# A change to a kernel

A Trainium2 kernel in Tile. Each change is traced through the code before it is run; then its result is given, and at the end why.

## The inputs

The reference program's inputs, by name, type and shape:

~~~text
L0_attn_x: float32 [4, 1024, 256]
L0_attn_w_qkv: float32 [768, 256]
L0_attn_w_proj: float32 [256, 256]
L0_attn_b_proj: float32 [256]
L0_attn_q_gamma: float32 [16]
L0_attn_q_beta: float32 [16]
L0_attn_k_gamma: float32 [16]
L0_attn_k_beta: float32 [16]
L0_ffn_w_gate: int32 [768, 256]
L0_ffn_w_up: int32 [768, 256]
L0_ffn_w_down: int32 [256, 768]
L1_attn_w_qkv: float32 [256, 768]
L1_attn_w_out: float32 [256, 256]
L1_attn_head_scales: float32 [8]
L1_ffn_norm_weight: float32 [256]
L1_ffn_router_weight: float32 [16, 256]
L1_ffn_router_bias: float32 [16]
L1_ffn_fc1_weight: float32 [12, 1024, 256]
L1_ffn_fc1_bias: float32 [12, 1024]
L1_ffn_fc2_weight: float32 [12, 256, 1024]
L1_ffn_fc2_bias: float32 [12, 256]
L1_ffn_constant_vectors: float32 [2, 256]
~~~

## The kernel

This version passes the check below. Parts that the changes do not touch are left out, as marked.

~~~python
from contextlib import ExitStack
import numpy as np
import concourse.bass as bass
import concourse.tile as tile
from concourse import mybir
from concourse._compat import with_exitstack
from concourse.masks import make_identity
F32 = mybir.dt.float32
BF16 = mybir.dt.bfloat16
I32 = mybir.dt.int32
AF = mybir.ActivationFunctionType
ALU = mybir.AluOpType
# ... lines 13 to 15 left out
P = 128
B, S, C = 4, 1024, 256
N = B * S
NT = N // P
TB = S // P
# ... lines 21 to 23 left out
FF1, E, EM, CAP = 1024, 16, 12, 512
ECH = CAP // P
NSLOT = EM * CAP
ROW = C + 4
NEG = -1.0e30
@with_exitstack
def postln_layers_kernel(ctx: ExitStack, tc: tile.TileContext, a: dict, out: bass.AP):
    nc = tc.nc
    const = ctx.enter_context(tc.tile_pool(name="const", bufs=1))
    dram = ctx.enter_context(tc.tile_pool(name="dram", bufs=1, space=DRAM))
    ident = const.tile([P, P], F32, name="ident")
    make_identity(nc, ident)
    mask_w = const.tile([P, 512], BF16, name="mask_w")
    nc.gpsimd.memset(mask_w, 0.0)
    nc.gpsimd.affine_select(
# ... lines 39 to 41 left out
        compare_op=ALU.is_ge,
        fill=NEG,
        base=0,
        channel_multiplier=1,
    )
    masked = const.tile([P, 512], BF16, name="masked")
    neg_half = const.tile([P, 1], F32, name="neg_half")
    nc.gpsimd.memset(neg_half, -0.5)
    ident_h = const.tile([P, P], BF16, name="ident_h")
    nc.vector.tensor_copy(ident_h, ident)
    ones_h = const.tile([P, P], BF16, name="ones_h")
    nc.gpsimd.memset(ones_h, 1.0)
    disp_d = dram.tile([NSLOT + 2 * N, ROW], F32, name="disp_d")
    acc_d = dram.tile([N + CAP, C], F32, name="acc_d")
    acc_rows = acc_d[0:N, :].rearrange("(p t) d -> p t d", t=NT)
    before = const.tile([P, P], F32, name="before")
    nc.gpsimd.memset(before, 1.0)
    nc.gpsimd.affine_select(
        out=before, in_=before, pattern=[[1, P]], compare_op=ALU.is_gt, fill=0.0, base=0, channel_multiplier=-1
    )
    ones = const.tile([P, P], F32, name="ones")
    nc.gpsimd.memset(ones, 1.0)
    eidx_i = const.tile([P, E], I32, name="eidx_i")
    nc.gpsimd.iota(eidx_i, pattern=[[1, E]], base=-E, channel_multiplier=0)
    eidx = const.tile([P, E], F32, name="eidx")
    nc.vector.tensor_copy(eidx, eidx_i)
    tok_i = const.tile([P, NT], I32, name="tok_i")
    nc.gpsimd.iota(tok_i, pattern=[[1, NT]], base=0, channel_multiplier=NT)
    none_f = const.tile([P, 2, NT], F32, name="none_f")
    for k in range(2):
        nc.vector.tensor_scalar_add(none_f[:, k], tok_i, float(NSLOT + k * N))
# ... lines 73 to 84 stand in the diff
        nc.gpsimd.tensor_scalar(rs, var, 1e-5, None, ALU.add)
        nc.gpsimd.tensor_tensor(rs, rs, neg_half.to_broadcast([P, n]), ALU.pow)
        return rs
    def normalise(x, mean, rs):
        nc.vector.tensor_scalar(x, x, mean, rs, ALU.subtract, ALU.mult)
    with ExitStack() as main:
        ps_s = main.enter_context(tc.tile_pool(name="ps_s", bufs=6, space=PSUM))
        ps_av = main.enter_context(tc.tile_pool(name="ps_av", bufs=1, space=PSUM))
        ps_m = main.enter_context(tc.tile_pool(name="ps_m", bufs=1, space=PSUM))
        wp = main.enter_context(tc.tile_pool(name="wp", bufs=1))
        act = main.enter_context(tc.tile_pool(name="act", bufs=1))
        only_first = ExitStack()
        fa = only_first.enter_context(tc.tile_pool(name="fa", bufs=1, side="right"))
        ordered = ExitStack()
# ... lines 99 to 101 left out
        def later(n, fn):
            due.append((now_at[0] + n, fn))
        def tick():
            now_at[0] += 1
            run = [f for at, f in due if at <= now_at[0]]
# ... lines 107 to 112 left out
        def bank(name, big):
            if big:
                return ps_s.tile([P, 512], F32, tag="s", name=name)
            return ps_m.tile([P, 512], F32, tag="m", name=name)
        def load_xin(b, j, name):
            t = fa.tile([P, 2, 256], F32, tag="xin", bufs=2, name=f"xin{name}_{b}_{j}")
            lo = b * S + j * 256
            nc.sync.dma_start(t, a["xT"][:, lo : lo + 256].rearrange("(c p) n -> p c n", p=P))
            return t
        w0 = fa.tile([P, 2, 3 * C], F32, name="w0")
# ... lines 123 to 133 left out
        cosT = fa.tile([P, TB, D0], F32, tag="tmp", bufs=1, name="cosT")
        nc.scalar.dma_start(cosT, a["cos"].rearrange("(t p) d -> p t d", p=P))
        sinT = act.tile([P, TB, D0], F32, tag="q1", bufs=G1, name="sinT")
# ... lines 137 to 142 left out
        wsum0 = act.tile([P, 2, 16], F32, tag="hT", bufs=1, name="wsum0")
        def centre(pr):
            w4 = w0[:, :, pr * 256 : (pr + 1) * 256].rearrange("p c (h d) -> p c h d", h=16)
            nc.vector.tensor_reduce(wsum0, w4, AX.X, ALU.add)
            nc.vector.tensor_scalar_mul(wsum0, wsum0, -1.0 / D0)
            nc.vector.tensor_tensor(w4, w4, wsum0.unsqueeze(3).to_broadcast([P, 2, 16, D0]), ALU.add)
# ... lines 149 to 151 left out
        gc, gs, bt = [], [], []
        for s in range(2):
            k = float(D0) ** -0.5 if s == 0 else 1.0
            c_, s_, b_ = [fa.tile([P, TB, D0], F32, name=f"rope_{n}_{s}") for n in ("gc", "gs", "bt")]
            x_ = fa.tile([P, TB, D0], F32, tag="tmpz", bufs=1, name=f"rope_x_{s}")
            for dst, vec, m in ((c_, gam, k * D0**0.5), (b_, bet, k)):
                nc.vector.tensor_tensor(dst, cosT, vec[:, s : s + 1, :].to_broadcast([P, TB, D0]), ALU.mult)
                nc.vector.tensor_scalar_mul(dst, dst, m)
            for dst, vec, m in ((s_, gam, k * D0**0.5), (x_, bet, k)):
                for to, of in swaps:
                    nc.vector.tensor_tensor(
                        dst[:, :, to], sinT[:, :, to], vec[:, s : s + 1, of].to_broadcast([P, TB, half]), ALU.mult
                    )
                nc.vector.tensor_scalar_mul(dst, dst, m)
            nc.vector.tensor_tensor(b_, b_, x_, ALU.add)
            gc.append(c_)
            gs.append(s_)
            bt.append(b_)
        tokq = []
        for i in range(2):
            tok = fa.tile([P, TB, 4, 32], F32, name=f"tokq_{i}")
            nc.gpsimd.memset(tok, 0.0)
            tokq.append(tok)
        tokk = fa.tile([P, TB, 4, 32], F32, name="tokk")
        nc.gpsimd.memset(tokk, 0.0)
        nc.gpsimd.memset(tokk[:, :, :, 16:17], 1.0)
        va0 = fa.tile([P, TB, H0, 32], F32, name="va0")
# ... lines 179 to 182 left out
        def project_qk(pr):
            b = 0
            xr = fa.tile([P, TB, 2, 8, D0], F32, tag="xr", bufs=1, name=f"xr_{b}_{pr}")
            ss = fa.tile([P, TB, 2, 8], F32, tag="ss", bufs=1, name=f"ss_{b}_{pr}")
            heads[b, pr] = (xr, ss)
            flat = ss.rearrange("p t s h -> p (t s h)")
            def roots(lo, hi):
                r = flat[:, lo:hi]
# ... lines 191 to 193 left out
            def piece(j, big):
                ps = bank(f"qk0_{b}_{pr}_{j}", big)
# ... lines 196 to 206 left out
                nc.scalar.copy(xr[:, 2 * j : 2 * j + 2].rearrange("p t s h d -> p (t s h d)"), ps)
                def sums():
                    nc.vector.tensor_reduce(
                        flat[:, j * 32 : (j + 1) * 32], sq.rearrange("p (h d) -> p h d", d=D0), AX.X, ALU.add
                    )
                if pr:
                    later(1, sums)
                    if j == 3:
                        later(2, lambda: roots(0, 128))
                else:
                    sums()
# ... lines 218 to 220 left out
        def project_v(b):
            def piece(j, big):
                xin = load_xin(b, j, "v") if b else xin0[j]
                ps = bank(f"v0_{b}_{j}", big)
# ... lines 225 to 233 left out
                nc.scalar.copy(va0[:, 2 * j : 2 * j + 2, :, 0:D0], ps.rearrange("p (t h d) -> p t h d", t=2, h=H0))
            return [lambda big, j=j: piece(j, big) for j in range(4)]
        qk_d, ss_d, v_d = {}, {}, {}
        for b in range(1, B):
            v_d[b] = dram.tile([P, TB * C], F32, name=f"v_d{b}")
            for pr in range(2):
                qk_d[b, pr] = dram.tile([P, TB * 256], F32, name=f"qk_d{b}{pr}")
                ss_d[b, pr] = dram.tile([P, TB * 16], F32, name=f"ss_d{b}{pr}")
# ... lines 242 to 246 left out
        def stash_qk(b, pr):
            kept = {}
            def piece(j, i, big):
                if (j, i) == (0, 0):
                    kept["x"] = act.tile([P, TB * 256], F32, tag="va1", bufs=1, name=f"xs_{b}_{pr}")
# ... lines 252 to 285 left out
        def load_heads(b, pr):
# ... lines 287 to 289 left out
            flat = ss.rearrange("p t s h -> p (t s h)")
# ... lines 291 to 307 left out
        class Maxima:
            def __init__(self, b, g, engines=None):
# ... lines 310 to 338 left out
                def steps():
# ... lines 340 to 350 left out
            def turn(self, s, u, big=False, name=""):
                pt = bank(f"pt{s}_{self.b}_{self.g}_{u}{name}", big)
                src = tokk if s else self.tok
# ... lines 354 to 373 left out
        class Attend:
# ... lines 375 to 405 left out
            def unload(self, qb, big=False):
                pt = bank(f"pto_{self.b}_{self.g}_{qb}", big)
# ... lines 408 to 420 left out
        xs = {}
        def load_x(b, t):
            x = act.tile([P, C], F32, tag="x", bufs=2 * TB, name=f"x_{b}_{t}")
            nc.sync.dma_start(x, a["x"][(b * TB + t) * P : (b * TB + t + 1) * P, :])
            xs[b, t] = x
            later(4, lambda x=x: nc.gpsimd.tensor_tensor(x, x, b0p, ALU.add))
        def wait(big):
            pass
        mvs, rrs, open_rows = {}, {}, set()
        def add_residual(b, t, ps, name):
            if t % 2 == 0:
                mvs[b] = act.tile([P, 2, 2], F32, tag="mv", bufs=4, name=f"mv_{name}_{b}_{t}")
            x, mv = xs[b, t], mvs[b]
            nc.vector.tensor_tensor(x, ps, x, ALU.add)
            st = act.tile([P, 6], F32, tag="bnst", bufs=4, name=f"st_{name}_{b}_{t}")
            nc.vector.bn_stats(st, x)
            nc.vector.bn_aggr(mv[:, t % 2], st)
            if t % 2:
                key = (b, t // 2)
                def root():
                    rs = inv_std(act, mv[:, :, 1], 2, f"{name}_{b}_{t}")
                    if name == "a1":
                        if t == 1:
                            rrs[b] = act.tile([P, TB], F32, tag="rr", bufs=2, name=f"rr_{b}")
                        rr = rrs[b][:, t - 1 : t + 1]
                        nc.gpsimd.tensor_tensor(rr, rs, rs, ALU.mult)
                        nc.gpsimd.tensor_tensor(rr, rr, mv[:, :, 1], ALU.mult)
                        inv_std(act, rr, 2, f"rms_{b}_{t}", rr)
                    def rows():
                        for i in range(2):
                            normalise(xs[b, t - 1 + i], mv[:, i, 0:1], rs[:, i : i + 1])
                        open_rows.discard(key)
                    later(1, rows)
                open_rows.add(key)
                later(1, root)
        def project_out(b, j, oT, w, name, big):
            ps = bank(f"pp{name}_{b}_{j}", big)
# ... lines 458 to 464 left out
        def out_project0(b):
            oTs = {}
            def turn(h, c, big):
                if c == 0:
                    oTs[h] = act.tile([P, 2, 512], F32, tag="hT", bufs=1, name=f"oTa0_{b}_{h}")
                pt = bank(f"pta0_{b}_{h}_{c}", big)
                for i in range(4):
                    nc.tensor.transpose(
                        pt[:, i * P : (i + 1) * P], oq0[b][:, 4 * h + i, c * P : (c + 1) * P], ident
                    )
                nc.scalar.copy(oTs[h][:, c, :], pt)
# ... lines 476 to 490 left out
        def turn_x(b, j, name, big):
            assert (b, j) not in open_rows
            d = act.tile([P, 2, 256], F32, tag="xT", bufs=2, name=f"xT{name}_{b}_{j}")
            pt = bank(f"ptx{name}_{b}_{j}", big)
            for c in range(2):
                for i in range(2):
                    o = (2 * c + i) * P
                    nc.tensor.transpose(pt[:, o : o + P], xs[b, 2 * j + i][:, c * P : (c + 1) * P], ident)
            nc.scalar.copy(d.rearrange("p c n -> p (c n)"), pt)
            return d
        def ffn0(b):
            xT, hT = {}, {}
            def turn(j, big):
                xT[j] = turn_x(b, j, "f", big)
            def gate_up(j, f, big):
                if f == 0:
                    hT[j] = act.tile([P, FF0 // P, 256], F32, tag="hT", bufs=1, name=f"hT_{b}_{j}")
                ps = bank(f"gu_{b}_{j}_{f}", big)
                for i, w in enumerate((wg, wu)):
# ... lines 510 to 519 left out
                nc.vector.scalar_tensor_tensor(sg, sg, 1.0, ps[:, 0:256], ALU.add, ALU.mult)
                nc.vector.tensor_tensor(hT[j][:, f, :], ps[:, 256:512], sg, ALU.mult)
            def down(j, i, big):
                dn = bank(f"dn_{b}_{j}_{i}", big)
                for f in range(FF0 // P):
                    nc.tensor.matmul(
                        dn[:, :C],
                        hT[j][:, f, i * P : (i + 1) * P],
# ... lines 528 to 531 left out
                add_residual(b, 2 * j + i, dn[:, :C], "f")
            out = [lambda big: turn(0, big)]
            for j in range(4):
                out += [lambda big, j=j, f=f: gate_up(j, f, big) for f in range(FF0 // P)]
                if j < 3:
                    out.append(lambda big, j=j: turn(j + 1, big))
# ... lines 538 to 540 left out
        def late_tile(b, shape, dt, tag, bufs, name):
            if b < B - 2:
                return act.tile(shape, dt, tag=tag, bufs=1, name=name)
            return tail.tile(shape, dt, tag=tag, bufs=bufs, name=name)
        def route(b):
# ... lines 546 to 548 left out
            def logits(j, big):
                if j == 0:
                    lgs[b] = act.tile([P, TB, E], F32, tag="lg", bufs=1, name=f"lg_{b}")
                pl = bank(f"pl_{b}_{j}", big)
                for i in range(2):
                    for c in range(2):
                        nc.tensor.matmul(
                            pl[:, i * E : (i + 1) * E],
# ... lines 557 to 561 left out
                routed.add((b, j))
                for i in range(2):
                    t = 2 * j + i
                    nc.vector.scalar_tensor_tensor(
                        lgs[b][:, t, :], pl[:, i * E : (i + 1) * E], rrs[b][:, t : t + 1], rb, ALU.mult, ALU.add
                    )
            tu, lo = [[lambda big, j=j, f=f: f(j, big) for j in range(4)] for f in (turn, logits)]
            return tu, lo
        def dispatch(b, big, part=None):
            n = TB if part is None else TB // 2
            first = 0 if part is None else part * n
            name = f"{b}" if part is None else f"{b}{'ab'[part]}"
            v = {}
            def small(key, w=n, dt=F32):
                v[key] = act.tile([P, w], dt, tag=f"v_{key}", bufs=1, name=f"{key}_{name}")
                return v[key]
            def over_e(t):
                return t.unsqueeze(2).to_broadcast([P, n, E])
            def logits():
                return lgs[b][:, first : first + n, :]
            eidx_b = eidx.unsqueeze(1).to_broadcast([P, n, E])
            rows = slice(b * TB + first, b * TB + first + n)
            def choose(k):
                assert (b, (first + n) // 2 - 1) in routed
                lg = logits()
                if k == 0:
# ... lines 588 to 594 stand in the diff
                nc.vector.tensor_tensor(o, lg, over_e(g), ALU.is_equal)
                nc.vector.tensor_tensor(o, o, eidx_b, ALU.mult)
                nc.vector.tensor_reduce(i, o, AX.X, ALU.min)
                nc.vector.tensor_tensor(o, eidx_b, over_e(i), ALU.is_equal)
                if k == 0:
                    nc.vector.scalar_tensor_tensor(lg, o, NEG, lg, ALU.mult, ALU.add)
                else:
                    nc.vector.tensor_tensor(v["w"][:, 1], g, v["g"][:, 0], ALU.subtract)
                    nc.vector.memset(v["w"][:, 0], 1.0)
                    nc.scalar.activation(v["w"][:, 1], v["w"][:, 1], AF.Exp)
            def queue():
                both, cum = v["both"], v["cum"]
                nc.vector.tensor_tensor(both, v["oh", 0], v["oh", 1], ALU.add)
# ... lines 608 to 651 stand in the diff
                    v["cv"] = fa.tile([P, 2, C], F32, tag="xin", bufs=2, name=f"cv_{name}")
                else:
# ... lines 654 to 665 stand in the diff
                    ins = nc.gpsimd.indirect_dma_start(
                        out=disp_d,
                        out_offset=bass.IndirectOffsetOnAxis(ap=v["si"][:, k, t : t + 1], axis=0),
                        in_=v["st", t // 2][:, t % 2, :],
                        in_offset=None,
                    )
# ... lines 672 to 700 stand in the diff
            def turn(j, big):
                if j == 0:
                    for g in range(G1):
                        qTs[b, g] = act.tile([P, S], F32, tag="q1", bufs=G1, name=f"qT1_{b}_{g}")
                        kTs[b, g] = act.tile([P, S], F32, tag="k1", bufs=G1, name=f"kT1_{b}_{g}")
                    va1[b] = act.tile([P, TB, C], F32, tag="va1", bufs=1, name=f"va1_{b}")
                xT[j] = turn_x(b, j, "a", big)
            def piece(j, s, big):
                ps = bank(f"p1_{b}_{j}_{s}", big)
                for i in range(2):
                    for c in range(2):
                        if s == 2:
                            lhs, rhs = xT[j][:, c, i * P : (i + 1) * P], w1v[:, c, :]
                        else:
                            lhs, rhs = (w1qf, w1k)[s][:, c, i * P : (i + 1) * P], xT[j][:, c, :]
                        nc.tensor.matmul(ps[:, i * 256 : (i + 1) * 256], lhs, rhs, start=c == 0, stop=c == 1)
                if s == 2:
                    nc.scalar.copy(va1[b][:, 2 * j : 2 * j + 2, :].rearrange("p t c -> p (t c)"), ps)
                else:
                    for g in range(G1):
                        to = (qTs, kTs)[s][b, g][:, j * 256 : (j + 1) * 256]
                        nc.scalar.copy(to, ps[:, g * 256 : (g + 1) * 256])
            out = []
            for j in range(4):
                out.append(lambda big, j=j: turn(j, big))
# ... lines 726 to 728 left out
        class Maxima1:
            def __init__(self, b, g):
                self.b, self.g = b, g
                self.part = act.tile([P, TB, 2, 4], F32, tag="part", bufs=3, name=f"part1_{b}_{g}")
                self.nmT = act.tile([P, S], BF16, tag="nmT", bufs=2, name=f"nmT_{b}_{g}")
            def unit(self, t, u):
# ... lines 735 to 747 left out
                for h in range(4):
                    part = self.part[:, t, u, h : h + 1]
                    if diag:
                        nc.vector.tensor_tensor_reduce(
                            masked[:, :n], scs[h][:, :n], mask_w[:, 512 - n :], -1.0, -NEG, ALU.add, ALU.min, part
# ... lines 753 to 755 left out
            def split(self, u):
# ... lines 757 to 760 left out
                for k in range(3):
                    nc.vector.tensor_copy(nm3[:, :, :, k], m)
                    if k < 2:
                        nc.vector.tensor_tensor(m, m, nm3[:, :, :, k], ALU.subtract)
            def turn(self, u):
                pt = ps_s.tile([P, S], BF16, tag="s", name=f"ptm_{self.b}_{self.g}_{u}")
                for i in range(4):
                    nc.tensor.transpose(
                        pt[:, i * P : (i + 1) * P], nm3[:, i].rearrange("p h d -> p (h d)"), ident_h
                    )
                nc.vector.tensor_copy(self.nmT[:, u * 512 : (u + 1) * 512], pt[:, :512])
        class Attend1:
            def __init__(self, m, oT):
                self.m, self.oT, self.b, self.g, self.pes = m, oT, m.b, m.g, {}
            def scores(self, i):
# ... lines 776 to 791 left out
                for hp in range(2):
# ... lines 793 to 795 left out
                    if kt >= 4 * qb:
                        d = pe[:, :, off : off + P]
                        nc.gpsimd.affine_select(
# ... lines 799 to 801 left out
                            compare_op=ALU.is_ge,
                            fill=0.0,
                            base=0,
                            channel_multiplier=-1,
                        )
                    pes.append(pe)
                self.pes[i] = pes
            def values(self, i):
# ... lines 810 to 816 left out
                for k, av in enumerate(self.av):
                    for h in range(4):
                        o = 32 * (4 * self.g + h)
                        nc.tensor.matmul(
                            av[32 * h : 32 * h + 32, off:],
                            ones[:, :32] if k else va1[self.b][:, kt, o : o + 32],
# ... lines 823 to 826 left out
                if kt == 4 * qb + 3:
# ... lines 828 to 831 left out
                    nc.scalar.copy(rc, self.av[1])
                    nc.scalar.copy(vs, self.av[0])
                    def divide(k):
# ... lines 835 to 837 left out
                        nc.gpsimd.tensor_tensor(to, vs[:, q], rc[:, q], ALU.mult)
# ... lines 839 to 841 left out
        oq0, oT1, ends = {}, {}, {}
        def first_units(b):
            oq0[b] = act.tile([P, TB, C], F32, tag="oq", bufs=2, name=f"oq0_{b}")
            last = None
            for g in range(G0):
                n = 4 * b + g
                at = Attend(groups[n], oq0[b])
                mx = groups.get(n + 1)
                for i in range(16):
                    for hp in range(2):
                        then = []
                        for j in range(2):
                            if mx is not None:
                                then += [at.head(i, 2 * hp + j), mx.head(i, 2 * (1 - hp) + j)]
                            elif hp == 0:
                                then += [at.head(i, 2 * j), at.head(i, 2 * j + 1)]
                        for fn in then:
                            fn()
                        if hp == 0:
                            if i > 0:
                                at.values(i - 1)
# ... lines 863 to 889 left out
        def second_units(b):
            oT1[b] = act.tile([P, G1, S], F32, tag="oq", bufs=2, name=f"oT1_{b}")
            mx = [Maxima1(b, g) for g in range(G1)]
            at = [Attend1(m, oT1[b]) for m in mx]
# ... lines 894 to 924 left out
        def weave(units, n, pieces, big, mid=(), at=0, side=(), side_at=0, rate=1):
            mid, side = list(mid), list(side)
            done, total = 0, len(pieces) + len(mid)
            for u, _ in enumerate(units):
# ... lines 929 to 932 left out
                if u >= at and mid:
# ... lines 934 to 943 left out
            for step in side:
                step()
                tick()
        def straight(pieces):
            for k, piece in enumerate(pieces):
# ... lines 949 to 963 left out
        b0p = wp.tile([P, C], F32, name="b0p")
        nc.sync.dma_start(b0p, a["b0p"].partition_broadcast(P))
        w0p = wp.tile([P, 2, C], F32, name="w0p")
        nc.sync.dma_start(w0p, a["w0p"].rearrange("(c p) f -> p c f", p=P))
        def dequant(src, name, n, scale):
            w = wp.tile([P, n, 2 * FF0 // n], F32, name=name)
            parts = []
            def load():
                wi = act.tile([P, n, 2 * FF0 // n], I32, tag="hT", bufs=1, name=f"{name}_i")
                nc.sync.dma_start(wi, a[src].rearrange("(c p) f -> p c f", p=P))
                parts.append(wi.rearrange("p c f -> p (c f)"))
# ... lines 975 to 983 left out
        w1k = wp.tile([P, 2, C], F32, name="w1k")
        nc.sync.dma_start(w1k, a["w1k"].rearrange("(c p) f -> p c f", p=P))
        w1v = wp.tile([P, 2, C], F32, name="w1v")
        nc.sync.dma_start(w1v, a["w1v"].rearrange("(c p) f -> p c f", p=P))
        w1o = wp.tile([P, 2, C], F32, name="w1o")
# ... lines 989 to 996 left out
        def geometric(c):
            if c == 0:
                nc.vector.tensor_tensor(dhs, dirs, hsc.unsqueeze(2).to_broadcast([P, H1, 3]), ALU.mult)
            nc.vector.tensor_tensor(wdir, w1q[:, c, :, 0:3], dirs, ALU.mult)
            nc.vector.tensor_reduce(wsum, wdir, AX.X, ALU.add)
            nc.vector.tensor_tensor(wdir, dhs, wsum.unsqueeze(2).to_broadcast([P, H1, 3]), ALU.mult)
            nc.vector.tensor_scalar_mul(w1q[:, c], w1q[:, c], float(D1) ** -0.5)
            nc.vector.tensor_tensor(w1q[:, c, :, 0:3], w1q[:, c, :, 0:3], wdir, ALU.add)
        wr = wp.tile([P, 2, E], F32, name="wr")
        nc.sync.dma_start(wr, a["wr"].rearrange("(c p) e -> p c e", p=P))
        rb = wp.tile([P, E], F32, name="rb")
# ... lines 1008 to 1010 left out
        nw = wp.tile([P, C], F32, name="nw")
        nc.sync.dma_start(nw, a["nw"].partition_broadcast(P))
        def router():
            nc.vector.tensor_tensor(wr, wr, nwc.unsqueeze(2).to_broadcast([P, 2, E]), ALU.mult)
        empty = {}
        def empty_slots(e):
            if e < 0:
                empty["z"] = z = act.tile([P, ECH, ROW], F32, tag="hT", bufs=1, name="empty")
                nc.gpsimd.memset(z, 0.0)
                none = act.tile([P, ECH], I32, tag="v_none", bufs=1, name="none")
                nc.gpsimd.iota(none, pattern=[[P, ECH]], base=N, channel_multiplier=1)
                nc.gpsimd.tensor_copy(z[:, :, ROW - 1].bitcast(I32), none)
            elif e < EM:
                to = disp_d[e * CAP : (e + 1) * CAP, :].rearrange("(c p) d -> p c d", p=P)
                nc.scalar.dma_start(to, empty["z"])
            else:
                rest = acc_d[N : N + CAP, :].rearrange("(c p) d -> p c d", p=P)
                based.append(nc.sync.dma_start(rest, empty["z"][:, :, 0:C]).ins)
        stash = []
        for b in range(1, B):
# ... lines 1031 to 1033 left out
        for k, i in enumerate((0, 2, 4, 6, 1, 3, 5, 7, *range(8, 16))):
# ... lines 1035 to 1053 left out
        prep = [lambda t=t: load_x(0, t) for t in range(TB)] + [lambda: geometric(0), lambda: geometric(1), router]
        prep += [lambda: empty_slots(-1)] + [lambda: None] * 3 + [lambda e=e: empty_slots(e) for e in range(EM + 1)]
        wg, steps = dequant("wg", "wg", 2, 1.0 / 127.0)
        prep += steps
        wu, steps = dequant("wu", "wu", 2, 0.5 / 127.0)
        prep += steps
        wd, steps = dequant("wd", "wd", 6, 1.0 / 127.0)
        prep += steps
        def first_end(b):
            return [lambda big: ends[b](big)] + out_project0(b)
        def second_end(b):
            tu, lo = route(b)
            out = [wait] * 3 + out_project1(b) + [wait, tu[0], wait]
            return out + [lo[0], tu[1], wait, lo[1], tu[2], wait, lo[2], tu[3], wait, lo[3]]
# ... lines 1068 to 1073 left out
        for t in range(TB):
            load_x(1, t)
        weave(first_units(1), 64, project_v(1) + first_end(0) + ffn0(0) + project1(0), False, [lambda big: load_heads(2, 0)], 30)
        for b in (1, 2):
            ffn = ffn0(b)
            ends_b = first_end(b)
            weave(
                second_units(b - 1),
                29,
                ends_b[:1] + load_v(b + 1) + [lambda big, b=b: load_heads(b + 1, 1)] + ends_b[1:] + ffn[:cut],
                True,
            )
            weave(
                first_units(b + 1),
                64,
                second_end(b - 1) + ffn[cut:] + project1(b),
                False,
# ... lines 1091 to 1097 stand in the diff
        tail = ctx.enter_context(tc.tile_pool(name="tail", bufs=1, side="right"))
        def load_expert(e, engine):
            f1 = mw.tile([P, 2, FF1], F32, tag="f1", bufs=2, name=f"f1_{e}")
            nc.sync.dma_start(f1, a["fc1"][e].rearrange("(c p) f -> p c f", p=P))
            f2 = mw.tile([P, FF1 // P, C], F32, tag="f2", bufs=2, name=f"f2_{e}")
            engine.dma_start(f2, a["fc2"][e].rearrange("(c p) f -> p c f", p=P))
            return f1, f2
        loaded = [load_expert(e, nc.sync) for e in range(2)]
        cvs = tail.tile([P, 2, C], F32, name="cvs")
        nc.sync.dma_start(cvs.rearrange("p k c -> p (k c)"), a["cv"].partition_broadcast(P))
        b1 = mw.tile([P, EM, FF1 // P], F32, name="b1")
        nc.sync.dma_start(b1.rearrange("p e f -> p (e f)"), a["b1"])
        b2 = mw.tile([P, EM, C], F32, name="b2")
        nc.sync.dma_start(b2.rearrange("p e c -> p (e c)"), a["b2"].partition_broadcast(P))
        weave(second_units(2), 29, first_end(3) + ffn0(3), True)
# ... lines 1113 to 1120 stand in the diff
            [proj[10], proj[11]],
            [proj[12], tu2[0]],
            [proj[13], proj[14]],
            [proj[15], lo2[0]],
            [tu2[1]],
            [lo2[1]],
            [tu2[2]],
            [lo2[2]],
            [tu2[3]],
# ... lines 1130 to 1148 stand in the diff
                fn()
        for _ in range(3):
            tick()
        out3[2](True)
        tick()
        out3[3](True)
        tick()
        tu[2](True)
        tick()
        lo[2](True)
# ... lines 1159 to 1205 stand in the diff
                for c in range(2):
                    nc.tensor.matmul(
                        ph[:, i * CAP : (i + 1) * CAP],
                        f1[:, c, (f + i) * P : (f + i + 1) * P],
                        dmT[:, c, :],
                        start=c == 0,
                        stop=c == 1,
                    )
            for i in range(2):
                nc.scalar.activation(
                    hT[:, f + i, :], ph[:, i * CAP : (i + 1) * CAP], AF.Gelu, bias=b1[:, e, f + i : f + i + 1]
                )
        yo = mo.tile([P, ECH, C], F32, tag="yo", bufs=2, name=f"yo_{e}")
        added.append([])
        for c in range(ECH):
            py = ps_av.tile([P, 512], F32, tag="av", name=f"py_{e}_{c}")
            for f in range(FF1 // P):
                nc.tensor.matmul(py[:, :C], hT[:, f, c * P : (c + 1) * P], f2[:, f, :], start=f == 0, stop=f == FF1 // P - 1)
            nc.vector.tensor_tensor(yo[:, c, :], py[:, :C], b2[:, e, :], ALU.add)
            nc.vector.tensor_scalar_mul(yo[:, c, :], yo[:, c, :], w[:, c : c + 1])
            ins = nc.gpsimd.indirect_dma_start(
                out=acc_d,
                out_offset=bass.IndirectOffsetOnAxis(ap=dm[:, c, C + 3 : C + 4].bitcast(I32), axis=0),
                in_=yo[:, c, :],
                in_offset=None,
                compute_op=ALU.add,
            )
            for other in added[e + 1]:
                tc.declare_no_dep(ins.ins, other, reason="different rows")
            for other in added[e] if e else based:
                tc.add_manual_dep(ins.ins, other.name, must, reason="the same rows")
            added[e + 1].append(ins.ins)
        if e + 2 < EM:
            loaded.append(load_expert(e + 2, nc.scalar))
    GRP = 4
    xo = []
    for t0 in range(0, NT, GRP):
        x = mo.tile([P, GRP, C], F32, tag="xo", bufs=NT // GRP, name=f"xo_{t0}")
        ins = nc.sync.dma_start(x, acc_rows[:, t0 : t0 + GRP, :])
        for other in added[EM]:
            tc.add_manual_dep(ins.ins, other.name, must, reason="all experts' rows")
        xo.append(x)
    done = []
    def finish(x, mv, rs, sh, t0):
        last = t0 + GRP == NT
        for t in range(GRP):
# ... lines 1252 to 1255 left out
            if t % 2 and last:
                lo = t0 + t - 1
                eng = nc.sync if t == 1 else nc.scalar
                eng.dma_start(out[lo * P : (lo + 2) * P, :].rearrange("(t p) d -> p t d", p=P), x[:, t - 1 : t + 1])
        if not last:
            nc.sync.dma_start(out[t0 * P : (t0 + GRP) * P, :].rearrange("(t p) d -> p t d", p=P), x)
    for k, x in enumerate(xo):
        t0 = k * GRP
        mv = mo.tile([P, GRP, 2], F32, tag="mvo", bufs=4, name=f"mvo_{t0}")
        for t in range(GRP):
            st = mo.tile([P, 6], F32, tag="bnst", bufs=4, name=f"st_o_{t0 + t}")
            nc.vector.bn_stats(st, x[:, t])
            nc.vector.bn_aggr(mv[:, t], st)
        rs = inv_std(mo, mv[:, :, 1], GRP, f"o_{t0}")
        sh = mo.tile([P, GRP], F32, tag="sho", bufs=4, name=f"sho_{t0}")
        nc.gpsimd.tensor_scalar(sh, mv[:, :, 0], -1.0, None, ALU.mult)
        nc.gpsimd.tensor_tensor(sh, sh, rs, ALU.mult)
        done.append((x, mv, rs, sh, t0))
# ... lines 1274 to 1276 left out
def _arrays(i):
    f = np.float32
    x = np.asarray(i["L0_attn_x"]).reshape(N, C)
# ... lines 1280 to 1287 left out
    w0 = np.concatenate([w0[:, k : k + C // 2] for k in (0, C, C // 2, C + C // 2)] + [w0[:, 2 * C :]], 1)
    arrays = {
# ... lines 1290 to 1301 left out
        "w1q": w1[:, :C],
        "w1k": w1[:, C : 2 * C],
        "w1v": w1[:, 2 * C :],
# ... lines 1305 to 1307 left out
        "nw": np.asarray(i["L1_ffn_norm_weight"]),
# ... lines 1309 to 1312 left out
        "b1": np.asarray(i["L1_ffn_fc1_bias"]).reshape(EM, FF1 // P, P).transpose(2, 0, 1).reshape(P, -1),
        "fc2": np.asarray(i["L1_ffn_fc2_weight"]).transpose(0, 2, 1),
        "b2": np.asarray(i["L1_ffn_fc2_bias"]).reshape(-1),
        "cv": np.asarray(i["L1_ffn_constant_vectors"]).reshape(-1),
    }
    return {k: np.ascontiguousarray(v) for k, v in arrays.items()}
def kernel(**inputs):
# ... lines 1320 to 1327 left out
    out = nc.dram_tensor("out_0", (N, C), F32, kind="ExternalOutput").ap()
# ... lines 1329 to 1331 left out
    return r.results[0]["out_0"].reshape(B, S, C)
~~~

## The check

Each version is built for the chip and then run in the instruction-level simulator with its race detector on. The run must end, and the outputs must be finite and agree with the reference within bounds. A version can fail by a data race, a semaphore race, a deadlock, NaN or inf, wrong values, a read of memory that it has not written, or a refusal by the build. The simulator fills memory that was never written with NaN and refuses most reads of bytes that still belong to an earlier tile. Tile gives a tile its slot at its first write; tiles of one tag take their slots in the order in which the code first writes them, while other ready work may be reordered; a deadlock over slots is found when the kernel is built.

## Change 1, to the kernel above

~~~diff
--- before.py
+++ after.py
@@ -73,12 +73,13 @@
     count = const.tile([P, E], F32, name="count")
     nc.gpsimd.memset(count, 0.0)
     spacer = const.tile([P, 1], F32, name="spacer")
-    def transpose_to(dst, src, pool, name):
+    spacer2 = const.tile([P, 1], F32, name="spacer2")
+    def transpose_to(dst, src, pool, name, copy):
         n = dst.shape[1]
         pt = pool.tile([P, 512], F32, tag="m", name=name)
         for i in range(n):
             nc.tensor.transpose(pt[:, i * P : (i + 1) * P], src(i), ident)
-        nc.any.tensor_copy(dst, pt[:, : n * P].rearrange("p (n q) -> p n q", n=n))
+        copy(dst, pt[:, : n * P].rearrange("p (n q) -> p n q", n=n))
     def inv_std(work, var, n, name, rs=None):
         if rs is None:
             rs = work.tile([P, n], F32, tag="rstd", bufs=4, name=f"rs_{name}")
@@ -588,7 +589,7 @@
                     t = late_tile(b, [P, 2, ROW], F32, "xn", 12, f"oh_{name}").rearrange("p i d -> p (i d)")
                     for i, key in enumerate((("oh", 0), ("oh", 1), "both", "cum")):
                         v[key] = t[:, i * n * E : (i + 1) * n * E].rearrange("p (t e) -> p t e", t=n)
-                    for key in ("g", "ei", "pk", "keep", "w", "step"):
+                    for key in ("g", "ei", "pk", "keep", "w", "step", "at"):
                         v[key] = act.tile([P, 2, n], F32, tag=f"v_{key}", bufs=1, name=f"{key}_{name}")
                 g, i, o = v["g"][:, k], v["ei"][:, k], v["oh", k]
                 nc.vector.tensor_reduce(g, lg, AX.X, ALU.max)
@@ -608,44 +609,47 @@
                 nc.vector.tensor_copy(cum[:, 0], count)
                 for t in range(n):
                     nc.vector.tensor_tensor(cum[:, t + 1] if t + 1 < n else count, cum[:, t], both[:, t], ALU.add)
+            def prepare():
+                ei, none = v["ei"], none_f[:, :, rows]
+                nc.vector.tensor_scalar(v["step"], ei, -float(EM), None, ALU.is_ge)
+                nc.vector.tensor_scalar(v["at"], ei, float(CAP), float(NSLOT), ALU.mult, ALU.add)
+                nc.vector.tensor_tensor(v["at"], v["at"], none, ALU.subtract)
+                v["meta"] = meta = act.tile([P, n, 4], F32, tag="v_meta", bufs=1, name=f"meta_{name}")
+                nc.vector.tensor_copy(meta[:, :, 0], ei[:, 0])
+                nc.vector.tensor_copy(meta[:, :, 3].bitcast(I32), tok_i[:, rows])
             def positions():
-                flat = v["both"].rearrange("p t e -> p (t e)")
-                pos = bank(f"pos_{name}", big)[:, : n * E]
-                nc.tensor.matmul(pos, before, flat, start=True, stop=False)
+                v["pos"] = pos = bank(f"pos_{name}", big)[:, : n * E]
+                nc.tensor.matmul(pos, before, v["both"].rearrange("p t e -> p (t e)"), start=True, stop=False)
                 nc.tensor.matmul(pos, ones, v["cum"].rearrange("p t e -> p (t e)"), start=False, stop=True)
-                nc.vector.tensor_copy(flat, pos)
             def slots():
-                pk, keep, w, ei, step = [v[key] for key in ("pk", "keep", "w", "ei", "step")]
+                pk, keep, w = v["pk"], v["keep"], v["w"]
+                none = none_f[:, :, rows]
+                nc.vector.tensor_copy(v["both"].rearrange("p t e -> p (t e)"), v["pos"])
                 for k, scr in enumerate((logits(), v["cum"])):
                     nc.vector.tensor_tensor(scr, v["both"], v["oh", k], ALU.mult)
                     nc.vector.tensor_reduce(pk[:, k], scr, AX.X, ALU.add)
-                none = none_f[:, :, rows]
                 nc.vector.tensor_scalar(keep, pk, float(CAP), None, ALU.is_lt)
                 nc.vector.tensor_tensor(w, w, keep, ALU.mult)
-                nc.vector.tensor_scalar(step, ei, -float(EM), None, ALU.is_ge)
-                nc.vector.tensor_tensor(keep, keep, step, ALU.mult)
-                nc.vector.scalar_tensor_tensor(pk, ei, float(CAP), pk, ALU.mult, ALU.add)
-                nc.vector.scalar_tensor_tensor(pk, pk, float(NSLOT), none, ALU.add, ALU.subtract)
+                nc.vector.tensor_tensor(keep, keep, v["step"], ALU.mult)
+                nc.vector.tensor_tensor(pk, pk, v["at"], ALU.add)
                 nc.vector.tensor_tensor(pk, pk, keep, ALU.mult)
                 v["si"] = si = act.tile([P, 2, n], I32, tag="v_si", bufs=2, name=f"si_{name}")
                 nc.vector.tensor_tensor(si, pk, none, ALU.add)
             def weights():
-                gs, gz, w = small("gs"), small("gz"), v["w"]
+                gs, gz, w, meta = small("gs"), small("gz"), v["w"], v["meta"]
                 nc.vector.tensor_tensor(gs, w[:, 0], w[:, 1], ALU.add)
                 nc.vector.tensor_scalar(gz, gs, 0.0, None, ALU.is_le)
                 nc.vector.tensor_tensor(gs, gs, gz, ALU.add)
                 nc.vector.reciprocal(gs, gs)
                 nc.vector.tensor_tensor(w, w, gs.unsqueeze(1).to_broadcast([P, 2, n]), ALU.mult)
-                v["meta"] = meta = act.tile([P, n, 4], F32, tag="v_meta", bufs=1, name=f"meta_{name}")
-                nc.vector.tensor_copy(meta[:, :, 0], v["ei"][:, 0])
                 nc.vector.tensor_tensor(meta[:, :, 1], w[:, 0], w[:, 1], ALU.subtract)
                 nc.vector.tensor_copy(meta[:, :, 2], w[:, 1])
-                nc.vector.tensor_copy(meta[:, :, 3].bitcast(I32), tok_i[:, rows])
+            def shares():
                 v["we"] = we = act.tile([P, n, 3], F32, tag="v_we", bufs=3, name=f"we_{name}")
                 wo = v["oh", 1][:, :, 1:4]
                 for k, t in enumerate((we, wo)):
                     nc.vector.tensor_tensor(
-                        t, v["oh", k][:, :, 1:4], w[:, k].unsqueeze(2).to_broadcast([P, n, 3]), ALU.mult
+                        t, v["oh", k][:, :, 1:4], v["w"][:, k].unsqueeze(2).to_broadcast([P, n, 3]), ALU.mult
                     )
                 nc.vector.tensor_tensor(we, we, wo, ALU.add)
                 if b < B - 2:
@@ -654,12 +658,17 @@
                     v["cv"] = cvs
                     return
                 nc.sync.dma_start(v["cv"].rearrange("p k c -> p (k c)"), a["cv"].partition_broadcast(P))
-            def stage(i):
-                v["st", i] = st = late_tile(b, [P, 2, ROW], F32, "xn", 12, f"row_{name}_{i}")
-                nc.vector.tensor_copy(st[:, :, C:ROW], v["meta"][:, 2 * i : 2 * i + 2, :])
-                for t in (2 * i, 2 * i + 1):
-                    r, u = st[:, t % 2, :], first + t
-                    nc.vector.scalar_tensor_tensor(r[:, 0:C], xs[b, u], rrs[b][:, u : u + 1], nw, ALU.mult, ALU.mult)
+            def staged(i):
+                if ("st", i) not in v:
+                    v["st", i] = late_tile(b, [P, 2, ROW], F32, "xn", 12, f"row_{name}_{i}")
+                return v["st", i]
+            def row(t):
+                u = first + t
+                nc.vector.scalar_tensor_tensor(
+                    staged(t // 2)[:, t % 2, 0:C], xs[b, u], rrs[b][:, u : u + 1], nw, ALU.mult, ALU.mult
+                )
+            def ends(i):
+                nc.vector.tensor_copy(staged(i)[:, :, C:ROW], v["meta"][:, 2 * i : 2 * i + 2, :])
             def send(t):
                 for k in range(2):
                     nc.gpsimd.memset(spacer, 0.0)
@@ -672,29 +681,40 @@
                     for other in sent:
                         tc.declare_no_dep(ins.ins, other, reason="different rows")
                     sent.append(ins.ins)
-            def base(t):
+            def base(t, k):
                 x, u = xs[b, first + t], first + t
-                nc.vector.scalar_tensor_tensor(
-                    x, v["st", t // 2][:, t % 2, 0:C], v["we"][:, t, 0:1], x, ALU.mult, ALU.add
+                vec = v["cv"][:, k - 1] if k else v["st", t // 2][:, t % 2, 0:C]
+                nc.vector.scalar_tensor_tensor(x, vec, v["we"][:, t, k : k + 1], x, ALU.mult, ALU.add)
+                if k == 2:
+                    based.append(nc.sync.dma_start(acc_rows[:, b * TB + u, :], x).ins)
+                    if b + 2 < B:
+                        load_x(b + 2, u)
+            def at_once(*fns):
+                return lambda: [fn() for fn in fns]
+            sends = [lambda t=t: send(t) for t in range(n)]
+            bases = [[lambda t=t, k=k: base(t, k) for k in range(3)] for t in range(n)]
+            rows_ = [lambda t=t: row(t) for t in range(n)]
+            ends_ = [lambda i=i: ends(i) for i in range(n // 2)]
+            out = [lambda: choose(0), lambda: choose(1)]
+            if b < B - 2:
+                out += [at_once(queue, prepare), positions, slots, at_once(weights, shares)]
+                for t in range(n):
+                    out.append(rows_[t] if t % 2 else at_once(ends_[t // 2], rows_[t]))
+                    out += [at_once(sends[t], bases[t][0]), *bases[t][1:]]
+                return out
+            steps = out + [at_once(queue, positions), prepare, slots, weights]
+            return steps, rows_, ends_, sends, [shares] + [fn for fns in bases for fn in fns]
+        sent, based = [], []
+        must = mybir.DependencyInfo(mybir.DependencyClass.Sync, mybir.DependencyReason.DATA)
+        def load_rows(e, dm):
+            n = ECH if e else 1
+            for c in range(0, ECH, n):
+                lo = e * CAP + c * P
+                ins = nc.sync.dma_start(
+                    dm[:, c : c + n], disp_d[lo : lo + n * P, :].rearrange("(c p) d -> p c d", p=P)
                 )
-                for k in range(2):
-                    nc.vector.scalar_tensor_tensor(
-                        x, v["cv"][:, k], v["we"][:, t, 1 + k : 2 + k], x, ALU.mult, ALU.add
-                    )
-                based.append(nc.sync.dma_start(acc_rows[:, b * TB + u, :], x).ins)
-                if b + 2 < B:
-                    load_x(b + 2, u)
-            def both_steps(t):
-                send(t)
-                base(t)
-            out = [lambda: choose(0), lambda: choose(1), queue, positions, slots, weights]
-            if b < B - 2:
-                for i in range(n // 2):
-                    out += [lambda i=i: stage(i), lambda i=i: both_steps(2 * i), lambda i=i: both_steps(2 * i + 1)]
-                return out
-            out += [lambda i=i: stage(i) for i in range(n // 2)] + [lambda t=t: send(t) for t in range(n)]
-            return out, [lambda t=t: base(t) for t in range(n)]
-        sent, based = [], []
+                for other in sent:
+                    tc.add_manual_dep(ins.ins, other.name, must, reason="rows of all tokens")
         qTs, kTs, va1 = {}, {}, {}
         def project1(b):
             xT = {}
@@ -1091,7 +1111,7 @@
                 [lambda big, b=b: load_heads(b + 2, 0)] if b + 2 < B else (),
                 30,
                 dispatch(b - 1, False),
-                30,
+                26,
             )
         only_first.close()
         mw = ctx.enter_context(tc.tile_pool(name="mw", bufs=1, side="right"))
@@ -1113,8 +1133,8 @@
         out2, (tu2, lo2) = out_project1(2), route(2)
         proj, out3, (tu, lo) = project1(3), out_project1(3), route(3)
         straight(proj[:4] + out2[:1] + proj[4:8] + out2[1:2])
-        steps2, sums2 = dispatch(2, True)
-        steps3, sums3 = dispatch(3, True, 0)
+        steps2, rows2, ends2, sends2, sums2 = dispatch(2, True)
+        steps3, rows3, ends3, sends3, sums3 = dispatch(3, True, 0)
         plan = [
             [out2[2], proj[8]],
             [out2[3], proj[9]],
@@ -1130,19 +1150,27 @@
             [lo2[3]],
         ]
         plan = [[lambda p=p: p(True) for p in ps] for ps in plan] + [[] for _ in range(17)]
-        for u, step in enumerate(steps2[:5]):
-            plan[12 + u].append(step)
-        plan[17] += steps2[5:8]
-        plan[18] += steps2[8:10]
-        for u, step in enumerate(steps2[10:]):
+        plan[12] += steps2[:1]
+        plan[13] += steps2[1:2]
+        plan[14] += steps2[2:4]
+        plan[15] += rows2[:2]
+        plan[16] += steps2[4:5] + rows2[2:4]
+        plan[17] += steps2[5:6] + ends2 + sums2[:1]
+        plan[18] += rows2[4:6]
+        plan[19] += rows2[6:8]
+        for u, step in enumerate(sends2):
             plan[18 + u].append(step)
-        for u, p in ((16, out3[0]), (17, out3[1]), (18, tu[0]), (19, lo[0]), (19, tu[1]), (20, lo[1])):
+        for u, step in enumerate(sums2[1:]):
+            plan[20 + u // 3].append(step)
+        for u, p in ((16, out3[0]), (17, out3[1]), (19, tu[0]), (20, lo[0]), (20, tu[1]), (21, lo[1])):
             plan[u].append(lambda p=p: p(True))
-        for u, step in enumerate(steps3[:5]):
-            plan[21 + u].append(step)
-        plan[26] += steps3[5:8]
-        for u in range(2):
-            plan[27 + u].append(steps3[8 + u])
+        plan[22] += steps3[:1]
+        plan[23] += steps3[1:2]
+        plan[24] += steps3[2:4]
+        plan[25] += rows3[:2]
+        plan[26] += steps3[4:5] + rows3[2:4]
+        plan[27] += steps3[5:6] + ends3 + sums3[:1]
+        plan[28] += sends3[:1]
         for u, _ in enumerate(second_units(3)):
             tick()
             for fn in plan[u]:
@@ -1159,47 +1187,40 @@
         tu[3](True)
         lo[3](True)
         assert not due
-        more, sums = dispatch(3, True, 1)
-        for step in steps3[10:] + more:
+        steps, rows, ends_, sends, sums = dispatch(3, True, 1)
+        for step in sends3[1:] + steps[:4] + rows[:1] + steps[4:] + ends_ + rows[1:] + sends:
+            step()
+        nc.scalar.activation(spacer2, ones[:, 0:1], AF.Gelu)
+        dm0 = tail.tile([P, ECH, ROW], F32, name="dm0")
+        load_rows(0, dm0)
+        for step in sums3[1:] + sums:
             step()
         ordered.close()
-        for step in sums2 + sums3 + sums:
-            step()
     ps_big = ctx.enter_context(tc.tile_pool(name="ps_ph", bufs=2, space=PSUM))
     ps_av = ctx.enter_context(tc.tile_pool(name="ps_py", bufs=2, space=PSUM))
     ps_m = ctx.enter_context(tc.tile_pool(name="ps_pt", bufs=2, space=PSUM))
     mo = ctx.enter_context(tc.tile_pool(name="mo", bufs=1))
-    must = mybir.DependencyInfo(mybir.DependencyClass.Sync, mybir.DependencyReason.DATA)
-    def load_rows(e):
-        dm = mo.tile([P, ECH, ROW], F32, tag="dm", bufs=2, name=f"dm_{e}")
-        n = ECH if e else 1
-        for c in range(0, ECH, n):
-            lo = e * CAP + c * P
-            ins = nc.sync.dma_start(
-                dm[:, c : c + n], disp_d[lo : lo + n * P, :].rearrange("(c p) d -> p c d", p=P)
-            )
-            for other in sent:
-                tc.add_manual_dep(ins.ins, other.name, must, reason="rows of all tokens")
-        return dm
     added = [[]]
-    rows = [load_rows(0)]
+    rows = [dm0]
     for e in range(EM):
         f1, f2 = loaded[e]
         dm = rows[e]
+        dmT = mo.tile([P, 2, CAP], F32, tag="dmT", bufs=2, name=f"dmT_{e}")
+        hT = mo.tile([P, FF1 // P, CAP], F32, tag="hTm", bufs=2, name=f"hTm_{e}")
         if e + 1 < EM:
-            rows.append(load_rows(e + 1))
+            rows.append(mo.tile([P, ECH, ROW], F32, tag="dm", bufs=2, name=f"dm_{e + 1}"))
+            load_rows(e + 1, rows[-1])
         w = mo.tile([P, ECH], F32, tag="w", bufs=2, name=f"w_{e}")
         nc.vector.scalar_tensor_tensor(w, dm[:, :, C], float(e - EM), dm[:, :, C + 1], ALU.is_equal, ALU.mult)
         nc.vector.tensor_tensor(w, w, dm[:, :, C + 2], ALU.add)
-        dmT = mo.tile([P, 2, CAP], F32, tag="dmT", bufs=2, name=f"dmT_{e}")
         for c in range(2):
             transpose_to(
                 dmT[:, c, :].rearrange("p (n q) -> p n q", n=ECH),
                 lambda i: dm[:, i, c * P : (c + 1) * P],
                 ps_m,
                 f"ptd_{e}_{c}",
+                nc.any.tensor_copy if e else nc.scalar.copy,
             )
-        hT = mo.tile([P, FF1 // P, CAP], F32, tag="hTm", bufs=2, name=f"hTm_{e}")
         for f in range(0, FF1 // P, 2):
             ph = ps_big.tile([P, S], F32, tag="big", name=f"ph_{e}_{f}")
             for i in range(2):
~~~

### Trace

1. The hunks, in order.
 - Const: `spacer2` is added, and `transpose_to` takes a `copy` argument.
 - `choose`: tag `v_at` [P, 2, n] is added.
 - Dispatch arithmetic: `prepare` takes over `step`, `at` and two columns of `meta`. The copy from PSUM `pos` into `both` moves from `positions` to `slots`. `shares` is split from `weights`.
 - `stage` becomes `row` and `ends` over a lazily created tile. `base` splits into three steps per token tile. New step lists are built, and `load_rows` and `must` move up.
 - The side start goes from 30 to 26.
 - The plan of the last second units is redrawn.
 - Tail: the sums move ahead of `ordered.close()`, a Gelu goes into `spacer2`, and `dm0` moves to `tail`. Tiles `dmT` and `hT` are created earlier.

2. `spacer2`: its only access is `nc.scalar.activation(spacer2, ones[:, 0:1], AF.Gelu)`. `ones` was set by `memset(ones, 1.0)`. Output and input are SBUF, legal for ScalarE, and nobody reads the result. Closed.

3. `transpose_to`: the one printed caller passes `nc.scalar.copy` for e = 0 and `nc.any.tensor_copy` otherwise. The source is one fp32 bank of 4 * 128 = 512 columns, and the destination is SBUF. The Trainium skill (PSUM) lets ScalarE read PSUM. Closed.

4. `prepare`: does it read only written data? `ei[:, 0]` and `ei[:, 1]` come from `choose(0)` and `choose(1)`, which lead every list. `none_f` and `tok_i` are constants. Old slot value: ei*512 + pk + 6144 - none. New: `at` = ei*512 + 6144 - none, then `pk + at`. For ei = -16 and pk = 3 both give -8192 + 6144 + 3 - none. All are integers below 2^24, so they are exact in fp32. `meta` gets columns 0 and 3 here and columns 1 and 2 in `weights`. `ends` reads all four later.

5. Early dispatches (b = 0, 1), n = 8. The list has 2 + 4 + 8 * 4 = 38 steps, and 64 - 26 = 38, so the last lands on unit 63. `late_tile` gives `xn` one slot there. `shares` reads `oh` last, then `ends(0)` first writes `row_0_0`. Tile 0: `ends(0)`, `row(0)`, then `send(0)` with `base(0,0)`, then k = 1 and 2. Tile 1: `row(1)`, `send(1)`, three bases. Tile 2 opens `row_0_1`, and every reader of `row_0_0` stands earlier in code. Tile 7 ends with `base(7,2)` and `load_x(b + 2, 7)`. `row(t)` always precedes `base(t, 0)`, which changes `x`, so sent rows keep the old x.

6. `load_x` now runs up to unit 63, and its b0p add comes four ticks later, in the next weave. After dispatch 0 that weave opens with an end piece, `load_v`, `load_heads` and the transposes of `out_project0`; after dispatch 1 it opens with the end piece and those transposes. Residual tile 7 is its last projection. Spread over 29 units, this comes after unit 3. The x tag has 16 slots: x_2 takes a slot whose last reader is the `acc_rows` DMA issued just before.

7. Is logits row 3 ready at unit 26? `choose` asserts it. `lo[3]` is piece 20 of `second_end`: 3 + 4 + 3 + 10. With `ffn[cut:]` of up to 36 and `project1` of 16, a total above about 50 puts piece 20 near or before unit 25. `cut` and the pacing lines are left out, so the margin cannot be formed. Nothing printed shows the assertion failing.

8. `pos` now stays live from `positions` to `slots`. With `big` false it sits in `ps_m`, tag `m`, bufs=1. `positions` is side step 3 at unit 29, and `slots` is step 4 at unit 30. A piece such as `gate_up` between them calls `bank(..., False)`, whose first matmul needs that one slot. Is there a cycle? The slot frees after `tensor_copy(both, pos)`. That copy needs only the two `pos` matmuls, which read `both` and `cum` from `queue`, so no data leads from the blocked piece to the copy.

9. Step 8 is a deadlock only if VectorE must keep code order, with `gate_up`'s `scalar_tensor_tensor` ahead of the copy. The check states that other ready work may be reordered, so the ready copy can go first and free the bank. What `ordered` enters (lines 99 to 101) is left out. If it pins every engine to code order, the cycle is real. This stays the chief risk, without a printed line that makes it certain.

10. With `big` true, `pos_2` is opened at plan 14 and read at 16, in `ps_s` with six banks. One bank held leaves five, and `Maxima1.unit` reads four score banks `scs[h]`, so a bank remains for a piece. `pos_3a` (24 to 26) is alike.

11. Plan indices. `steps2` is choose, choose, queue+positions, prepare, slots, weights: entries 0 to 5 at units 12, 13, 14, 14, 16, 17. `ends2` and `shares` follow weights in unit 17. `rows2` covers 15, 16, 18 and 19 in pairs. `sends2` t = 0..7 is at 18..25. At unit 18, `rows2[4:6]` precedes send 0, which needs only row 0. At 25, send 7 needs row 7 from 19. The 24 bases fall at 20..27, the last at 20 + 23//3 = 27. The plan has 12 + 17 = 29 entries, so index 28 is legal.

12. Dispatch 3a: `lo[1]` at 21 precedes `choose` at 22. `out3[0]` is at 16, its root at 17 and its rows at 18, before `tu[0]` at 19. `out3[1]` is at 17, its rows at 19, before `tu[1]` at 20. `lg_3` is first written at 20, after slots2 at 16. One-slot tags: `w_3a` is written at 23, after `shares` of 2 at 17. `meta_3a` is written at 24, after `ends2` at 17. `at_3a` is written at 24, after slots2 at 16.

13. Final lists: `sends3[1:]`, `steps[:4]`, row 0, slots, weights, ends, rows 1 to 3, sends. `si_3b` is the fifth tile of a two-slot tag. It takes the slot of `si_2`, whose sends ended at 25. `v_we` has three slots for 2, 3a and 3b. `xn` in `tail`: 5 + 3 + 3 = 11 of 12. The `oh` tile needs 4 * 8 * 16 = 512 of 520 words.

14. `load_rows(0, dm0)` runs after every send, so `sent` is complete and each DMA gets a Sync edge. The Trainium skill (DMA) says neither queue nor engine orders a dependent DMA; these edges supply the wait. `based` is complete before expert 0's accumulates, which depend on each entry. Both `must` and `load_rows` are bound before use.

15. Space: `tail` grows by 4 * 260 * 4 = 4160 B and `act` by 64 B per partition. The full sum cannot be formed from the printed pools, so a small chance of a space refusal stays.

16. Weighing: tile lifetimes, indices and DRAM edges all close. The riskiest new access is the late read of `v["pos"]` from the one-bank `ps_m`. It closes on the copy in `slots`, which depends only on finished matmuls and may be scheduled ahead. The forecast is a pass, with a build-time slot deadlock as the leading alternative.

Verdict before the run: it passes the check (chance of passing: 62 in 100).

### Result

The version deadlocked.

~~~text
DeadlockException: Deadlock detected!
Tile gu_1_2_4_9115 (needed by I-9116, InstMatmult from kernel.py::512) is waiting for a slot of tag 'm' of pool 'ps_m' (bufs=1); all of that tag's slots are held by pos_0_9112.
If the tiles on a line above must be live at the same time, raise bufs= for their tag or give some of them another tag.
  line 1350, in kernel: with tile.TileContext(nc) as tc:
~~~

## Trying a fix

Step 8 found it: `pos_0` holds the only `ps_m` slot across side steps while `gu_1_2_4` wants it. The deadlock refutes step 9's escape, a copy that overtakes. With `big` false, the copy must again follow the matmuls directly; with `big` true it may wait.

~~~diff
--- before.py
+++ after.py
@@ -622,8 +622,11 @@
                 nc.tensor.matmul(pos, before, v["both"].rearrange("p t e -> p (t e)"), start=True, stop=False)
                 nc.tensor.matmul(pos, ones, v["cum"].rearrange("p t e -> p (t e)"), start=False, stop=True)
+                if not big:
+                    nc.vector.tensor_copy(v["both"].rearrange("p t e -> p (t e)"), pos)
             def slots():
                 pk, keep, w = v["pk"], v["keep"], v["w"]
                 none = none_f[:, :, rows]
-                nc.vector.tensor_copy(v["both"].rearrange("p t e -> p (t e)"), v["pos"])
+                if big:
+                    nc.vector.tensor_copy(v["both"].rearrange("p t e -> p (t e)"), v["pos"])
                 for k, scr in enumerate((logits(), v["cum"])):
                     nc.vector.tensor_tensor(scr, v["both"], v["oh", k], ALU.mult)
~~~

For dispatches 0 and 1 the copy comes before the next piece, so the slot frees without waiting on later work; `slots` then reads the same `both`. Step counts and space stay unchanged. `pos_2`, held from unit 14 to 16, and `pos_3a`, from 24 to 26, still take one of six `ps_s` banks. Four score banks and one piece fit in the other five, but left-out users could need more. That hidden deadlock is the main remaining risk. Chance of passing: 80 in 100.

The patched version passed the check.

The run confirms that copying `pos` inside `positions` when `big` is false cures the fault; the patched version was not run on a chip. "must again follow the matmuls directly" is too strong: any place before the next work that opens tag `m`, a piece's or a unit's, would do. The early dispatches give up only the delayed copy; `pos_2`, `pos_3a` and `pos_3b` keep it, and no deadlock over `ps_s` showed.

## Why change 1 failed

A PSUM slot returns to its tag only after the last read of its tile, so a one-slot tag is safe only if that read does not wait behind work that needs the same slot. The message shows that `pos_0` held the one slot of `ps_m` that `gu_1_2_4` needed. The copy that would free it stands in `slots`, after that piece in the code, and the scheduler did not pull it ahead. The likely reason is that `ordered`, whose lines are left out, keeps VectorE in code order, so that the copy waits behind `gate_up`'s `scalar_tensor_tensor`, which needs the blocked matmuls. Before change 1, `positions` ended with its own copy, so no piece came between.

On a chip. The build stops while the instructions are being ordered, so no program exists and nothing reaches a chip.

The trace in hindsight. Step 9 went wrong. Step 8 had the right lines, but step 9 named the closing edge of the cycle and then let it go because "the ready copy can go first and free the bank". That treats permission to reorder ready work as a promise that the scheduler will do so. The printed `ordered = ExitStack()`, closed only after the last dispatch, was a reason to doubt it.

Step 8's test was also too narrow. It looked for a data path from the blocked piece to the copy, while the place of the copy in VectorE's order suffices if the scheduler keeps that order. Step 16 rested the forecast on the same point.

Step 5's count of 38 steps holds; that they end at unit 63 also needs one side step per unit, and the pacing lines of `weave` are left out. Also true is step 10's point that the later dispatches hold one of six banks: the patched version still delays their copy and passed.

To carry over. When a change moves the last access of a tile into a later step of interleaved work, count the slots that its tag has left for the pieces in between. If none is left, and work that needs one stands ahead of that access on its engine, do not count on the scheduler pulling the access forward.
